# A change to a kernel

A Trainium2 kernel in raw Bass. Each change is traced through the code before it is run; then its result is given, and at the end why.

## The inputs

The reference program's inputs, by name, type and shape:

~~~text
x: float32 [16, 256, 256]
ctx_1024: float32 [16, 256, 256]
L0_attn_A_log: float32 [256, 16]
L0_attn_W_delta: float32 [256, 64]
L0_attn_W_dt: float32 [64, 256]
L0_attn_b_dt: float32 [256]
L0_attn_W_B: float32 [256, 16]
L0_attn_W_C: float32 [256, 16]
L0_attn_D: float32 [256]
L0_ffn_gate_kernel: float32 [256, 64]
L0_ffn_w0: float32 [64, 256, 512]
L0_ffn_w1: float32 [64, 256, 512]
L0_ffn_wo: float32 [64, 512, 256]
~~~

## The kernel

This version passes the check below. Parts that the changes do not touch are left out, as marked.

~~~python
from contextlib import ExitStack
import concourse.bass as bass
from concourse import mybir
ALU = mybir.AluOpType
ACT = mybir.ActivationFunctionType
AX_X = mybir.AxisListType.X
F32 = mybir.dt.float32
F16 = mybir.dt.float16
BF16 = mybir.dt.bfloat16
I32 = mybir.dt.int32
U32 = mybir.dt.uint32
P = 128
B, L, D = 16, 256, 256
N = 16
R = 64
E, F = 64, 512
DC = D // P
FC = F // P
TOK = B * L
TT = TOK // P
NP = B // 2
PT = 2 * L
# ... lines 23 to 26 left out
SW = L // SEG
LAG = 3
STEPS = L + LAG * (SEG - 1)
BLK = 8
BR = L // BLK
assert SEG * B == P and BLK * B == P
WRING = 4
UNROLL = 16
MT = E + 2 * TOK // P
SPAN = 2 * MT
# ... lines 37 to 40 left out
    for stage in stages:
        with ExitStack() as K.ctx:
            stage(K)
def settle(eng):
    eng.nop(nofuse=True)
# ... lines 46 to 77 left out
def refined_scales(dve, nc, sem, count, mv, var, rstd, nmr):
# ... lines 79 to 83 left out
    nc.vector.tensor_tensor(t, t, var[:, :], ALU.mult).then_inc(sem, 1)
    dve.wait_ge(sem, count + 3)
    nc.vector.tensor_scalar(t, t, -0.5, 1.5, ALU.mult, ALU.add).then_inc(sem, 1)
    dve.wait_ge(sem, count + 4)
    nc.vector.tensor_tensor(r, r, t, ALU.mult).then_inc(sem, 1)
    dve.wait_ge(sem, count + 5)
    nc.vector.scalar_tensor_tensor(out=t, in0=mv[:, :, 0], scalar=-1.0, in1=r, op0=ALU.mult,
                                   op1=ALU.mult).then_inc(sem, 1)
def load_and_constants(K):
    nc, sem = K.nc, K.sem
# ... lines 94 to 99 left out
    x_in = [sem(f"x_in{g}") for g in range(NP)]
    st = sem("ln1_stats")
# ... lines 102 to 107 left out
    def _(sp):
        for g in range(NP):
            sp.dma_start(K.x[:, g * PTT:(g + 1) * PTT, :],
                         K.x_dram[g * PT:(g + 1) * PT, :].rearrange("(t p) d -> p t d", p=P)).then_inc(x_in[g], 16)
# ... lines 112 to 129 left out
    def _(dve):
        for g in range(NP):
            dve.wait_ge(x_in[g], 16)
# ... lines 133 to 135 left out
        nc.vector.tensor_scalar(var[:, :], mv[:, :, 1], EPS, None, ALU.add).then_inc(st, 1)
# ... lines 137 to 139 left out
        nc.vector.tensor_scalar(K.a_neg[:, :, :], K.a_neg[:, :, :], -1.0, None, ALU.mult).then_inc(consts, 1)
    @block.gpsimd
    def _(pool):
        nc.gpsimd.memset(K.ident[:, :], 0.0).then_inc(ident0, 1)
        nc.gpsimd.memset(K.bc_sel[:, :, :], 0.0).then_inc(sel0, 1)
        pool.wait_ge(ident0, 1)
        nc.gpsimd.affine_select(out=K.ident[:, :], in_=K.ident[:, :], compare_op=ALU.not_equal, fill=1.0, base=0,
                                pattern=[[-1, P]], channel_multiplier=1).then_inc(consts, 1)
        for q in range(3):
            pool.wait_ge(sel0, q + 1)
            nc.gpsimd.affine_select(out=K.bc_sel[:, :, :], in_=K.bc_sel[:, :, :], compare_op=ALU.not_equal,
                                    fill=1.0, base=-2 * N * q, pattern=[[-1, 2 * N], [0, P]],
                                    channel_multiplier=1).then_inc(sel0, 1)
def prepare(K):
    nc, sem = K.nc, K.sem
    with ExitStack() as c:
        sb = lambda name, shape, dt=F32: c.enter_context(nc.sbuf_tensor(name, shape, dt))
        ps = lambda name, shape: c.enter_context(nc.psum_tensor(name, shape, F32))
        xn = [sb(f"pr_xn{u}", [P, PTT, D]) for u in range(2)]
        low = sb("pr_low", [R, PT])
# ... lines 160 to 168 left out
        xt_ps = [ps(f"pr_xt{u}", [P, DC, PT]) for u in range(2)]
# ... lines 170 to 173 left out
        turned = sem("pr_turned")
# ... lines 175 to 181 left out
        s_hi, s_rest, s_mid, s_lo, s_midc = (sem("pr_" + x) for x in ("hi", "rst", "mid", "lo", "midc"))
        block = c.enter_context(nc.Block())
        @block.vector
        def _(dve):
            start(dve, xt_ok, s_rest, s_lo, d_max, d_abs, d_u, d_c)
            def take_turned(p, u):
                dve.wait_ge(turned, after(p))
                settle(dve)
                nc.vector.tensor_copy(K.xt[:, :, bass.ds(p * PT, PT)], xt_ps[u][:, :, :]).then_inc(xt_ok, 1)
            def pair(q, u):
# ... lines 192 to 207 left out
                nc.vector.scalar_tensor_tensor(out=az[:, :, :], in0=z_sb[:, :, :], scalar=-1.0, in1=z_sb[:, :, :],
                                               op0=ALU.mult, op1=ALU.max).then_inc(d_abs, 1)
# ... lines 210 to 212 left out
                nc.vector.tensor_scalar(uz[:, :, :], ez[:, :, :], 1.0, None, ALU.add).then_inc(d_u, 1)
                dve.wait_ge(d_u, after(p))
                dve.wait_ge(p_s, after(p - 1))
                nc.vector.scalar_tensor_tensor(out=cz[:, :, :], in0=uz[:, :, :], scalar=-1.0, in1=ez[:, :, :],
                                               op0=ALU.add, op1=ALU.subtract).then_inc(d_c, 1)
# ... lines 218 to 220 left out
        def _(act):
            start(act, norm, low_ok, s_hi, s_mid, s_midc, z_ok, a_exp, a_ln)
            nc.scalar.preload_act_table_set("natural_log_exp_and_others")
            def normalize(p, u):
                act.wait_ge(turned, after(p - 2))
# ... lines 226 to 232 left out
            def pair(q, u):
# ... lines 234 to 237 left out
                nc.scalar.activation(low[:, :], low_ps[0:R, :], ACT.Copy).then_inc(low_ok, 1)
                act.wait_ge(bc_mm, after(p))
                settle(act)
                nc.scalar.activation(K.bc3[0:2 * N, cols], bc_ps[0:2 * N, :], ACT.Copy).then_inc(s_hi, 1)
# ... lines 242 to 246 left out
                nc.scalar.activation(mid[:, :], rest[:, :], ACT.Copy).then_inc(s_mid, 1)
# ... lines 248 to 255 left out
                nc.scalar.activation(K.bc3[2 * N:4 * N, cols], mid[:, :], ACT.Copy).then_inc(s_midc, 1)
# ... lines 257 to 266 left out
        def _(pool):
            start(pool, p_s, p_delta, p_dx)
            def pair(q, u):
# ... lines 270 to 278 left out
                nc.gpsimd.tensor_tensor(K.delta[:, :, cols], K.delta[:, :, cols], mz[:, :, :],
                                        ALU.add).then_inc(p_delta, 1)
# ... lines 281 to 283 left out
                nc.gpsimd.tensor_tensor(K.dx[:, :, cols], K.delta[:, :, cols], K.xt[:, :, cols],
                                        ALU.mult).then_inc(p_dx, 1)
            over_pairs(pool, pair)
        @block.tensor
        def _(pe):
            start(pe, turned, low_mm, bc_mm, z_mm)
            def turn(p, u):
# ... lines 291 to 296 left out
                m.then_inc(turned, 1)
# ... lines 298 to 322 left out
def scan_states(K):
    nc, sem = K.nc, K.sem
    S = N * DC
# ... lines 326 to 329 left out
    with ExitStack() as c:
        sb = lambda name, shape, dt=F32: c.enter_context(nc.sbuf_tensor(name, shape, dt))
        ps = lambda name, shape: c.enter_context(nc.psum_tensor(name, shape, F32))
# ... lines 333 to 358 left out
        def _(act):
            act.sem_inc(b_ok, AHEAD)
            act.sem_inc(y_out, 1)
            act.wait_ge(da0, 2)
            def copy_b(p, n):
                act.wait_ge(spread, p * N + n + 1)
                act.wait_ge(u_ok, done(p, n, BRING, N))
                nc.scalar.activation(b_sb[n % BRING][:, :], b_ps[n % 2][:, :], ACT.Copy).then_inc(b_ok, 1)
            def take_y(p):
                act.wait_ge(summed, done(p, S - 1))
                settle(act)
                nc.scalar.activation(K.delta[:, :, bass.ds(p * PT, PT)], y_ps[:, :, :], ACT.Copy).then_inc(y_out, 1)
# ... lines 371 to 391 left out
        def _(pool):
            pool.sem_inc(u_ok, AHEAD)
            with pool.Fori(0, NP) as p:
                for n in range(N):
# ... lines 396 to 398 left out
                    nc.gpsimd.tensor_tensor(u_sb[n % URING][:, :, :], K.dx[:, :, bass.ds(p * PT, PT)],
                                            over_chunks(b_sb[n % BRING]), ALU.mult).then_inc(u_ok, 1)
        @block.vector
        def _(dve):
            for i in range(2):
                nc.vector.memset(da_ps[i][:, :], 0.0).then_inc(da0, 1)
            for dh in range(DC):
                nc.vector.tensor_scalar(diag[:, dh, :], K.ident[:, :], K.d_skip[:, dh:dh + 1], None,
                                        ALU.mult).then_inc(diag_ok, 1)
            dve.sem_inc(h_ok, AHEAD)
            dve.sem_inc(hc_ok, AHEAD)
            def scans(p, n):
                dve.wait_ge(u_ok, done(p, n, unit=N))
                dve.wait_ge(hc_ok, done(p, n, HRING, N))
                for dh in range(DC):
                    dve.wait_ge(da_ok, p * S + n * DC + dh + 1)
                    nc.vector.tensor_tensor_scan(h_sb[n % HRING][:, dh, :], da_ps[dh][:, :], u_sb[n % URING][:, dh, :],
                                                 0.0, ALU.mult, ALU.add).then_inc(h_ok, 1)
            def times_c(p, n):
# ... lines 418 to 420 left out
                nc.vector.tensor_tensor(hc_sb[n % RING][:, :, :], h_sb[n % HRING][:, :, :], over_chunks(c_ps[n % 2]),
                                        ALU.mult).then_inc(hc_ok, 1)
# ... lines 423 to 434 left out
        def _(pe):
            pe.sem_inc(summed, AHEAD)
# ... lines 437 to 468 left out
def distances(K):
    nc, sem = K.nc, K.sem
    with ExitStack() as c:
        sb = lambda name, shape, dt=F32: c.enter_context(nc.sbuf_tensor(name, shape, dt))
        ps = lambda name, shape: c.enter_context(nc.psum_tensor(name, shape, F32))
# ... lines 474 to 495 left out
        set_up = sem("di_set_up")
# ... lines 497 to 505 left out
        K.wave_in = sem("wave_in")
# ... lines 507 to 509 left out
        def _(sp):
# ... lines 511 to 517 left out
            sp.wait_ge(set_up, 2)
# ... lines 519 to 528 left out
        def _(pool):
            start(pool, yt_ok, sq2_ok)
            def copy_y(q, u):
# ... lines 532 to 534 left out
                nc.gpsimd.tensor_copy(yt[u], K.delta[:, :, bass.ds(p * PT, PT)]).then_inc(yt_ok, 1)
            def pair(q, u):
# ... lines 537 to 539 left out
                nc.gpsimd.tensor_tensor(sq2[u][:, :], sq[u][:, 0, :], sq[u][:, 1, :], ALU.add).then_inc(sq2_ok, 1)
# ... lines 541 to 544 left out
            nc.gpsimd.memset(ones[:, :], 1.0).then_inc(set_up, 1)
            nc.gpsimd.memset(K.wave[:, :], 0.0).then_inc(set_up, 1)
            over_pairs(pool, pair)
        @block.vector
        def _(dve):
            start(dve, x_ok, ct_ok)
            def pair(q, u):
# ... lines 552 to 554 left out
                nc.vector.tensor_tensor(x_rows(p), x_rows(p), y_ps[:, :, :], ALU.add).then_inc(x_ok, 1)
# ... lines 556 to 559 left out
                nc.vector.tensor_scalar(var[:, :], mv[:, :, 1], EPS, None, ALU.add).then_inc(stt, 1)
# ... lines 561 to 565 left out
                nc.vector.tensor_scalar(ct_sb[u][:, :, :], ct_ps[:, :, :], -2.0, None, ALU.mult).then_inc(ct_ok, 1)
            over_pairs(dve, pair)
        @block.scalar
        def _(act):
            start(act, aa_ok, root, s_ok, st_ok, sq_ok, d_ok)
            for u in range(2):
                act.sem_inc(stored[u], 16)
# ... lines 573 to 589 left out
            def pair(q, u):
# ... lines 591 to 593 left out
                nc.scalar.activation(st_sb[u], st_ps[:, :, :], ACT.Copy).then_inc(st_ok, 1)
# ... lines 595 to 610 left out
        def _(pe):
# ... lines 612 to 651 left out
            pe.wait_ge(set_up, 1)
            over_pairs(pe, pair)
def wave(K):
    nc, sem = K.nc, K.sem
    with ExitStack() as c:
        sb = lambda name, shape, dt=F32: c.enter_context(nc.sbuf_tensor(name, shape, dt))
# ... lines 658 to 666 left out
        set_up = sem("wv_set_up")
# ... lines 668 to 674 left out
        K.code_in = sem("code_in")
        block = c.enter_context(nc.Block())
        @block.gpsimd
        def _(pool):
# ... lines 679 to 682 left out
            nc.gpsimd.affine_select(out=shift[:, :], in_=shift[:, :], compare_op=ALU.not_equal, fill=1.0, base=B,
                                    pattern=[[-1, P]], channel_multiplier=1).then_inc(set_up, 1)
            nc.gpsimd.memset(edge_big[0:B, :], BIG).then_inc(set_up, 1)
            nc.gpsimd.memset(first[0:B, :], 0.0).then_inc(set_up, 1)
# ... lines 687 to 697 left out
        def _(dve):
            nc.vector.memset(r[:, 0, :], BIG).then_inc(m_ok, 1)
            nc.vector.memset(r[:, 1:LAG + 1, 0:1], BIG).then_inc(edge_ok, LAG)
            dve.wait_ge(set_up, 3)
# ... lines 702 to 711 left out
            for t in range(STEPS):
# ... lines 713 to 721 left out
                nc.vector.tensor_tensor_scan(r[:, t + 1, 1:SW + 1], m_sb[:, t % MR, :],
                                             K.wave[:, t * SW:(t + 1) * SW], first_left, ALU.min,
                                             ALU.add).then_inc(r_ok, 1)
# ... lines 725 to 734 left out
        def _(act):
# ... lines 736 to 740 left out
            act.wait_ge(set_up, 3)
# ... lines 742 to 748 left out
        def _(pe):
            pe.wait_ge(set_up, 3)
# ... lines 751 to 755 left out
def trace_back(K):
    nc, sem = K.nc, K.sem
    with ExitStack() as c:
        sb = lambda name, shape, dt=F32: c.enter_context(nc.sbuf_tensor(name, shape, dt))
        up = sb("tb_up", [P, BR, L], F16)
# ... lines 761 to 772 left out
        entry = sb("tb_entry", [P, 1])
# ... lines 774 to 779 left out
        hi = sb("tb_hi", [P, BR])
        lo = sb("tb_lo", [P, BR])
# ... lines 782 to 785 left out
        raw, set_up = sem("tb_raw"), sem("tb_set_up")
        cx_in = sem("tb_cx_in")
        st = sem("tb_steps")
        gathered = sem("tb_gathered")
        shifted = sem("tb_shifted")
        turned = sem("tb_turned")
# ... lines 792 to 802 left out
        def _(pool):
# ... lines 804 to 806 left out
            nc.gpsimd.affine_select(out=shift[:, :], in_=shift[:, :], compare_op=ALU.not_equal, fill=1.0, base=-B,
                                    pattern=[[-1, P]], channel_multiplier=1).then_inc(set_up, 1)
            nc.gpsimd.affine_select(out=entry0[:, :], in_=entry0[:, :], compare_op=ALU.is_ge, fill=0.0,
                                    base=-B * (BLK - 1), pattern=[[0, 1]], channel_multiplier=1).then_inc(set_up, 1)
            nc.gpsimd.iota(col[:, :], [[1, L]], base=0, channel_multiplier=0,
                           allow_small_or_imprecise_dtypes=True).then_inc(set_up, 1)
            nc.gpsimd.iota(col_up[:, :], [[2, L]], base=0, channel_multiplier=0,
                           allow_small_or_imprecise_dtypes=True).then_inc(set_up, 1)
            nc.gpsimd.iota(col_dg[:, :], [[2, L]], base=-1, channel_multiplier=0,
                           allow_small_or_imprecise_dtypes=True).then_inc(set_up, 1)
            nc.gpsimd.iota(maps[1][:, :], [[1, L + 2]], base=-2, channel_multiplier=0,
                           allow_small_or_imprecise_dtypes=True).then_inc(set_up, 1)
            nc.gpsimd.memset(maps[0][:, 0:2], 0.0).then_inc(set_up, 1)
        @block.vector
        def _(dve):
            n = [0]
            def did(ins):
                n[0] += 1
                ins.then_inc(st, 1)
                return n[0]
            view = lambda a: K.codes[:, :, :, a, :].rearrange("p s i j -> p i s j")
            to = lambda x: x[:, :, :].rearrange("p i (s j) -> p i s j", j=SW)
            dve.wait_ge(set_up, 7)
# ... lines 830 to 879 left out
            nc.vector.tensor_copy(lo[:, :], ex_i[:, :]).then_inc(gathered, 1)
            dve.wait_ge(turned, 2)
# ... lines 882 to 887 left out
        def _(pe):
            pe.wait_ge(set_up, 1)
# ... lines 890 to 893 left out
            nc.tensor.transpose(hi_ps[0:BR, 0:P], hi[:, :], K.ident[:, :]).then_inc(turned, 1)
            nc.tensor.transpose(lo_ps[0:BR, 0:P], lo[:, :], K.ident[:, :]).then_inc(turned, 1)
def expand(K):
    nc, sem = K.nc, K.sem
    with ExitStack() as c:
        sb = lambda name, shape, dt=F32: c.enter_context(nc.sbuf_tensor(name, shape, dt))
        ps = lambda name, shape: c.enter_context(nc.psum_tensor(name, shape, F32))
# ... lines 901 to 905 left out
        on = [sb(f"ex_on{u}", [P, 2, L]) for u in range(2)]
# ... lines 907 to 917 left out
        xt_ps = [ps(f"ex_xt_ps{u}", [P, DC, L]) for u in range(2)]
# ... lines 919 to 935 left out
        def _(sp):
            for u in range(4):
                sp.sem_inc(xn_out[u], 16)
# ... lines 939 to 950 left out
        def _(pool):
            nc.gpsimd.iota(col[:, :], [[1, L]], base=0, channel_multiplier=0,
                           allow_small_or_imprecise_dtypes=True).then_inc(col_ok, 1)
            start(pool, both)
            with pool.Fori(0, B // 2) as q:
                for u in range(2):
                    b = q * 2 + u
                    pool.wait_ge(sides, after(b))
                    nc.gpsimd.tensor_tensor(left[u][:, :, :], left[u][:, :, :], right[u][:, :, :],
                                            ALU.mult).then_inc(both, 1)
        @block.vector
        def _(dve):
            start(dve, x_ok, xt_ok, kept, mask)
            dve.wait_ge(col_ok, 1)
            nc.vector.tensor_scalar(hi1[:, :, :], K.hi[:, :, :], 1.0, None, ALU.add).then_inc(ends_ok, 1)
            nc.vector.tensor_scalar(lo1[:, :, :], K.lo[:, :, :], -1.0, 1.0, ALU.mult, ALU.add).then_inc(ends_ok, 1)
# ... lines 967 to 970 left out
            def add(b, u):
# ... lines 972 to 974 left out
                nc.vector.tensor_tensor(rows, rows, e_ps[u][:, :, :], ALU.add).then_inc(x_ok, 1)
# ... lines 976 to 993 left out
            nc.vector.tensor_scalar(var[:, :], mv[:, :, 1], EPS, None, ALU.add).then_inc(stt, 1)
            dve.wait_ge(root, 1)
            refined_scales(dve, nc, stt, 2, mv, var, rstd, nmr)
            def take_turned(b, u):
                dve.wait_ge(t_ok, after(b))
                dve.wait_ge(l_mm, after(b - 2))
                nc.vector.tensor_copy(xt[u][:, :, :], xt_ps[u][:, :, :]).then_inc(xt_ok, 1)
# ... lines 1001 to 1016 left out
            def keep(b, u):
# ... lines 1018 to 1021 left out
                nc.vector.tensor_copy(K.top_at[:, :, bass.ds(b * 2, 2)], by_choice(most_at[u])).then_inc(kept, 1)
# ... lines 1023 to 1032 left out
        def _(act):
# ... lines 1034 to 1058 left out
            def batch(q, u4):
# ... lines 1060 to 1064 left out
                nc.scalar.activation(logits[u][:, :, :], l_ps[u][:, 0:2, 0:E], ACT.Copy).then_inc(l_ok, 1)
# ... lines 1066 to 1070 left out
        def _(pe):
# ... lines 1072 to 1091 left out
            def batch(q, u4):
# ... lines 1093 to 1097 left out
                for t in range(2):
                    for c_ in range(DC):
                        m = nc.tensor.matmul(l_ps[u][:, t, 0:E], xt[u][:, c_, t * P:(t + 1) * P],
                                             K.gate[:, c_, :], start=(c_ == 0), stop=(c_ == DC - 1))
# ... lines 1102 to 1104 left out
def route(K):
    nc, sem = K.nc, K.sem
    MG = 8
    groups = 2 * TT // MG
    with ExitStack() as c:
# ... lines 1110 to 1118 stand in the diff
        hot = [sb(f"ro_hot{i}", [P, E, TT]) for i in range(2)]
        chosen = sb("ro_chosen", [P, E, TT], BF16)
        going = sb("ro_going", [P, E, TT], BF16)
        upto = sb("ro_upto", [P, E, TT], BF16)
        picked = [sb(f"ro_picked{i}", [P, E, TT]) for i in range(2)]
        first = sb("ro_first", [P, E, TT])
        count = sb("ro_count", [P, E], I32)
        up = sb("ro_up", [P, E], I32)
        tiles = sb("ro_tiles", [P, E])
# ... lines 1128 to 1135 stand in the diff
        lo = sb("ro_lo", [P, 2 * TT])
        gap = sb("ro_gap", [P, TT])
# ... lines 1138 to 1145 stand in the diff
        table_ps = ps("ro_table", [P, 512])
        set_up, raw = sem("ro_set_up"), sem("ro_raw")
        st = sem("ro_steps")
        sums = sem("ro_sums")
        exp_ok = sem("ro_exp_ok")
# ... lines 1151 to 1153 left out
        entered_ok = sem("ro_entered_ok")
        used = sem("ro_used")
        entry_ok = sem("ro_entry_ok")
        block = c.enter_context(nc.Block())
        @block.gpsimd
        def _(pool):
            nc.gpsimd.memset(later[:, :], 0.0).then_inc(raw, 1)
            nc.gpsimd.memset(ones[:, :], 1.0).then_inc(set_up, 1)
# ... lines 1162 to 1173 stand in the diff
            nc.gpsimd.affine_select(out=later[:, :], in_=later[:, :], compare_op=ALU.is_gt, fill=-1.0, base=0,
                                    pattern=[[1, P]], channel_multiplier=-1).then_inc(set_up, 1)
            pool.wait_ge(entry_ok, 1)
            for k in range(groups):
                pool.wait_ge(marks, 2 * k + 1)
                if k >= 2:
# ... lines 1180 to 1186 stand in the diff
            nc.scalar.activation(ex[:, :], gap[:, :], ACT.Exp).then_inc(exp_ok, 1)
        @block.vector
        def _(dve):
            n = [0]
            def did(ins):
# ... lines 1192 to 1198 stand in the diff
                did(nc.vector.tensor_tensor(hot[i][:, :, :], over_tiles(expert[:, :], E),
                                            K.top_at[:, i:i + 1, :].broadcast_to([P, E, TT]), ALU.is_equal))
            dve.wait_ge(st, n[0])
            did(nc.vector.tensor_tensor(chosen[:, :, :], hot[0][:, :, :], hot[1][:, :, :], ALU.add))
            dve.wait_ge(st, n[0])
            flat = lambda x: x[:, :, :].rearrange("p e t -> p (e t)")
            nc.vector.tensor_tensor_scan(flat(upto), flat(going), flat(chosen), 0.0, ALU.mult,
                                         ALU.add).then_inc(sums, 1)
# ... lines 1207 to 1211 left out
            did(nc.vector.tensor_tensor(K.weight[:, 1, :], ex[:, :], K.weight[:, 0, :], ALU.mult))
            dve.wait_ge(ranks, 1)
            did(nc.vector.tensor_scalar(count[:, :], count_ps[:, 0:E], float(P - 1), None, ALU.add))
            dve.wait_ge(st, n[0])
            did(nc.vector.tensor_scalar(up[:, :], count[:, :], P.bit_length() - 1, None, ALU.arith_shift_right))
            dve.wait_ge(st, n[0])
            did(nc.vector.tensor_scalar(tiles[:, :], up[:, :], 1.0, None, ALU.max))
            dve.wait_ge(st, n[0])
            did(nc.vector.tensor_tensor_scan(ends[:, :], one[:, :], tiles[:, :], 0.0, ALU.mult, ALU.add))
# ... lines 1221 to 1226 stand in the diff
            did(nc.vector.tensor_scalar(start_at[:, :], start_at[:, :], float(P), None, ALU.mult))
            dve.wait_ge(st, n[0])
            for g in range(4):
                did(nc.vector.tensor_tensor(first[:, g * GE:(g + 1) * GE, :], rank_ps[g][:, :, :],
                                            over_tiles(start_at[:, g * GE:(g + 1) * GE], GE), ALU.add))
            dve.wait_ge(st, n[0])
            for i in range(2):
                did(nc.vector.tensor_tensor(picked[i][:, :, :], hot[i][:, :, :], first[:, :, :], ALU.mult))
            dve.wait_ge(st, n[0])
            for i in range(2):
                did(nc.vector.tensor_reduce(pos[:, i, :], picked[i][:, :, :].rearrange("p e t -> p t e"), AX_X,
                                            ALU.add))
            dve.wait_ge(st, n[0])
            did(nc.vector.tensor_copy(pos_i[:, :, :], pos[:, :, :]))
            dve.wait_ge(st, n[0])
# ... lines 1242 to 1252 stand in the diff
                [P, MG, n])
            places = lambda n: place[:, 0:n].rearrange("p (a j) -> p a j", a=1).broadcast_to([P, MG, n])
            dve.sem_inc(entry_ok, 1)
# ... lines 1256 to 1274 stand in the diff
            for g in range(4):
                es = slice(g * GE, (g + 1) * GE)
                nc.tensor.matmul(rank_ps[g][:, :, :], ones[:, :], upto[:, es, :], start=True, stop=False)
                m = nc.tensor.matmul(rank_ps[g][:, :, :], later[:, :], chosen[:, es, :], start=False, stop=True)
            m.then_inc(ranks, 1)
            for k in range(groups):
# ... lines 1281 to 1287 stand in the diff
    one = lambda w: w[bass.ds(e, 1), :, :].rearrange("a (c p) f -> p (a c) f", p=P)
    for w, dram in zip(K.w[r], (K.w0_dram, K.w1_dram, K.wo_dram)):
        sp.dma_start(w[:, :, :], one(dram)).then_inc(K.w_in[r], 16)
def experts(K):
    nc, sem = K.nc, K.sem
# ... lines 1293 to 1311 stand in the diff
        silu_ok = sem("mo_silu_ok")
# ... lines 1313 to 1323 stand in the diff
                for r in range(WRING):
                    _, end = span(sp, (q - 1) * WRING + r)
                    sp.wait_ge(down_mm, end * FC + FC)
                    settle(sp)
# ... lines 1328 to 1366 stand in the diff
                for i in range(2):
                    for c_ in range(DC):
                        ins = nc.tensor.matmul(h_ps[m][:, i * P:(i + 1) * P], K.w[r][i][:, c_, m * P:(m + 1) * P],
                                               xt[:, c_, :], start=(c_ == 0), stop=(c_ == DC - 1))
                ins.then_inc(up_mm, 1)
            def down(g, r, m):
                pe.wait_ge(inter_ok, g * FC + (FC + m + 1))
                if m == 0:
                    pe.wait_ge(o_ok, g + 1)
# ... lines 1376 to 1378 left out
            with pe.Fori(0, E // UNROLL) as q:
                next_span = span(pe, q * UNROLL)
                for i in range(UNROLL):
                    r = i % WRING
                    first, end = next_span
                    pe.wait_ge(K.w_in[r], q * (UNROLL // WRING * 48) + (i // WRING + 1) * 48)
                    settle(pe)
                    with pe.Fori(first, end) as g:
# ... lines 1387 to 1389 left out
                        if i + 1 < UNROLL:
                            next_span = span(pe, q * UNROLL + i + 1)
                        up(g, r, 2)
                        down(g, r, 0)
                        up(g, r, 3)
                        down(g, r, 1)
                        turn(g + 1)
                        down(g, r, 2)
# ... lines 1398 to 1421 stand in the diff
                    nc.vector.tensor_tensor(inter[m][:, :], silu[m][:, :], h_ps[m][:, P:2 * P],
# ... lines 1423 to 1436 stand in the diff
    with ExitStack() as c:
        got = [[c.enter_context(nc.sbuf_tensor(f"co_got{u}_{i}", [P, G, D], F32)) for i in range(2)]
               for u in range(RING)]
        got_in = [sem(f"co_got_in{u}") for u in range(RING)]
# ... lines 1441 to 1443 left out
        rows = lambda k, first=0: bass.ds(first + k * G * P, G * P)
# ... lines 1445 to 1454 left out
        def _(dve):
            for k in range(TT // G):
                u = k % RING
                dve.wait_ge(got_in[u], k // RING * 32 + 32)
                for i in range(2):
                    if i:
                        dve.wait_ge(added, k * 2 * G + G)
                    for g in range(G):
                        t = k * G + g
                        nc.vector.scalar_tensor_tensor(out=K.x[:, t, :], in0=got[u][i][:, g, :],
                                                       scalar=K.weight[:, i, t:t + 1], in1=K.x[:, t, :],
                                                       op0=ALU.mult, op1=ALU.add).then_inc(added, 1)
# ... lines 1467 to 1473 left out
def build(nc, x, ctx_in, a_log, w_delta, w_dt, b_dt, w_b, w_c, d_skip, gate, w0, w1, wo, out):
    K = Chip()
    K.nc = nc
    with ExitStack() as ctx:
        K.ctx = ctx
        sb = lambda name, shape, dt=F32: ctx.enter_context(nc.sbuf_tensor(name, shape, dt))
# ... lines 1480 to 1486 stand in the diff
        K.w_b_dram, K.w_c_dram, K.d_skip_dram, K.gate_dram = w_b, w_c, d_skip, gate
        K.w0_dram, K.w1_dram, K.wo_dram = w0, w1, wo
        K.out_dram = out.rearrange("b l d -> (b l) d")
        K.x = sb("x", [P, TT, D])
        K.ident = sb("ident", [P, P])
        K.gate = sb("gate", [P, DC, E])
        K.hi = sb("hi", [P, 2, B])
        K.lo = sb("lo", [P, 2, B])
        K.codes = sb("codes", [P, SEG, BR, 2, SW], F16)
        K.cx = K.codes[:, :, :, :, :].rearrange("p s i a j -> p (s i a j)").bitcast(F32).rearrange(
            "p (t d) -> p t d", d=D)
        with ExitStack() as c_wave:
            K.wave = c_wave.enter_context(nc.sbuf_tensor("wave", [P, STEPS * SW], F32))
            with ExitStack() as ssm:
# ... lines 1501 to 1514 left out
                K.bc_sel = spare[0:6 * N, TOK:TOK + 2 * N * P].rearrange("p (m q) -> p m q", q=P)
# ... lines 1516 to 1518 left out
        sb3 = lambda name, shape, dt=F32: ctx.enter_context(nc.sbuf_tensor(name, shape, dt))
        K.w = [[sb3(f"w0_{r}", [P, DC, F]), sb3(f"w1_{r}", [P, DC, F]), sb3(f"wo_{r}", [P, FC, D])]
               for r in range(WRING)]
        K.w_in = [K.sem(f"w_in{r}") for r in range(WRING)]
        K.top = sb3("top", [P, 2, TT])
# ... lines 1524 to 1531 stand in the diff
        'L0_attn_W_C', 'L0_attn_D', 'L0_ffn_gate_kernel', 'L0_ffn_w0', 'L0_ffn_w1', 'L0_ffn_wo']
_OUTS = [((B, L, D), 'float32')]
def kernel(**inputs):
    import numpy as _np
# ... lines 1536 to 1551 left out
~~~

## The check

Each version is built for the chip and then run in the instruction-level simulator with its race detector on. The run must end, and the outputs must be finite and agree with the reference within bounds. A version can fail by a data race, a semaphore race, a deadlock, NaN or inf, wrong values, a read of memory that it has not written, or a refusal by the build. The simulator fills memory that was never written with NaN and refuses most reads of bytes that still belong to an earlier tile. The race detector takes semaphore waits and drains, with what follows from them, as order. Queue order serves between TensorE's matmuls and transposes, except in the row-tile case below; on another engine it does not order a compute instruction's write after an earlier compute instruction's read, whatever the distance. It also counts as data races, when nothing orders them, two engines on one PSUM bank and 32-partition quadrant, reads included; two matmuls from different row tiles of one tiling mode into one bank and quadrant; and two Pool instructions in which different Q7 cores both read or both write the same 16 partitions, the cores being counted from each operand's start partition. A wait on an engine's compute instruction covers its earlier compute instructions. Most reads of SBUF or PSUM bytes last written under another tensor's name are refused, padding included.

## Change 1, to the kernel above

~~~diff
--- before.py
+++ after.py
@@ -1110,9 +1110,9 @@
         sb = lambda name, shape, dt=F32: c.enter_context(nc.sbuf_tensor(name, shape, dt))
         ps = lambda name, shape: c.enter_context(nc.psum_tensor(name, shape, F32))
         expert = sb("ro_expert", [P, E])
-        place = sb("ro_place", [P, MT + 1])
+        place = sb("ro_place", [P, MT + 2])
         token = sb("ro_token", [P, 2, TT])
-        empty = sb("ro_empty", [P, 1])
+        empty = [sb(f"ro_empty{u}", [P, 1]) for u in range(2)]
         entry = sb("ro_entry", [P, 2 * TT])
         ones = sb("ro_ones", [P, P], BF16)
         later = sb("ro_later", [P, P], BF16)
@@ -1128,8 +1128,11 @@
         one = sb("ro_one", [P, E])
         ends = sb("ro_ends", [P, E])
         start_at = sb("ro_start", [P, E])
+        odd = sb("ro_odd", [P, 1], I32)
         hi_i = sb("ro_hi_i", [P, 2, TT], I32)
         lo_i = sb("ro_lo_i", [P, 2, TT], I32)
+        low_i = sb("ro_low_i", [P, 2, TT], I32)
+        low = sb("ro_low", [P, 2 * TT])
         pos = sb("ro_pos", [P, 2, TT])
         pos_i = sb("ro_pos_i", [P, 2, TT], I32)
         hi = sb("ro_hi", [P, 2 * TT])
@@ -1138,8 +1141,8 @@
         ex = sb("ro_exp", [P, TT])
         ex1 = sb("ro_exp1", [P, TT])
         at_lo = [sb(f"ro_at_lo{i}", [P, MG, P]) for i in range(2)]
-        at_hi = [sb(f"ro_at_hi{i}", [P, MG, MT + 1]) for i in range(2)]
-        entered = [sb(f"ro_entered{i}", [P, MG, MT + 1]) for i in range(2)]
+        at_hi = [sb(f"ro_at_hi{i}", [P, MG, MT + 2]) for i in range(2)]
+        entered = [sb(f"ro_entered{i}", [P, MG, MT + 2]) for i in range(2)]
         GE = E // 4
         rank_ps = [ps(f"ro_rank{g}", [P, GE, TT]) for g in range(4)]
         count_ps = ps("ro_count_ps", [P, 512])
@@ -1162,12 +1165,13 @@
             nc.gpsimd.memset(one[:, :], 1.0).then_inc(set_up, 1)
             nc.gpsimd.iota(expert[:, :], [[1, E]], base=0, channel_multiplier=0,
                            allow_small_or_imprecise_dtypes=True).then_inc(set_up, 1)
-            nc.gpsimd.iota(place[:, :], [[1, MT + 1]], base=0, channel_multiplier=0,
+            nc.gpsimd.iota(place[:, :], [[1, MT + 2]], base=0, channel_multiplier=0,
                            allow_small_or_imprecise_dtypes=True).then_inc(set_up, 1)
             nc.gpsimd.iota(token[:, :, :], [[TOK, 2], [P, TT]], base=-2 * TOK, channel_multiplier=1,
                            allow_small_or_imprecise_dtypes=True).then_inc(set_up, 1)
-            nc.gpsimd.iota(empty[:, :], [[1, 1]], base=2 * TOK, channel_multiplier=1,
-                           allow_small_or_imprecise_dtypes=True).then_inc(set_up, 1)
+            for u in range(2):
+                nc.gpsimd.iota(empty[u][:, :], [[1, 1]], base=2 * TOK + u * P, channel_multiplier=1,
+                               allow_small_or_imprecise_dtypes=True).then_inc(set_up, 1)
             nc.gpsimd.memset(going[:, :, :], 1.0).then_inc(raw, 1)
             pool.wait_ge(raw, 2)
             nc.gpsimd.memset(going[:, :, 0:1], 0.0).then_inc(set_up, 1)
@@ -1180,7 +1184,7 @@
                     pool.wait_ge(used, k - 1)
                 value = entry[:, k * MG:(k + 1) * MG].rearrange("p (k a) -> p k a", a=1)
                 nc.gpsimd.tensor_tensor(entered[k % 2][:, :, :], at_hi[k % 2][:, :, :],
-                                        value.broadcast_to([P, MG, MT + 1]), ALU.mult).then_inc(entered_ok, 1)
+                                        value.broadcast_to([P, MG, MT + 2]), ALU.mult).then_inc(entered_ok, 1)
         @block.scalar
         def _(act):
             act.wait_ge(gap_ok, 1)
@@ -1192,7 +1196,7 @@
                 n[0] += 1
                 ins.then_inc(st, 1)
                 return ins
-            dve.wait_ge(set_up, 8)
+            dve.wait_ge(set_up, 9)
             nc.vector.tensor_tensor(gap[:, :], K.top[:, 1, :], K.top[:, 0, :], ALU.subtract).then_inc(gap_ok, 1)
             over_tiles = lambda x, n: x.rearrange("p (e a) -> p e a", a=1).broadcast_to([P, n, TT])
             for i in range(2):
@@ -1221,6 +1225,12 @@
             dve.wait_ge(st, n[0])
             did(nc.vector.tensor_tensor(start_at[:, :], ends[:, :], tiles[:, :], ALU.subtract))
             dve.wait_ge(st, n[0])
+            did(nc.vector.tensor_copy(odd[:, :], ends[:, E - 1:E]))
+            dve.wait_ge(st, n[0])
+            did(nc.vector.tensor_scalar(odd[:, :], odd[:, :], 1, None, ALU.bitwise_and))
+            dve.wait_ge(st, n[0])
+            did(nc.vector.tensor_tensor(ends[:, E - 1:E], ends[:, E - 1:E], odd[:, :], ALU.add))
+            dve.wait_ge(st, n[0])
             did(nc.vector.scalar_tensor_tensor(out=K.span[:, :], in0=ends[:, :], scalar=float(SPAN), in1=start_at[:, :],
                                                op0=ALU.mult, op1=ALU.add))
             dve.wait_ge(st, n[0])
@@ -1242,11 +1252,13 @@
             did(nc.vector.tensor_scalar(hi_i[:, :, :], pos_i[:, :, :], P.bit_length() - 1, None,
                                         ALU.arith_shift_right))
             did(nc.vector.tensor_scalar(lo_i[:, :, :], pos_i[:, :, :], P - 1, None, ALU.bitwise_and))
+            did(nc.vector.tensor_scalar(low_i[:, :, :], pos_i[:, :, :], 2 * P - 1, None, ALU.bitwise_and))
             dve.wait_ge(st, n[0])
             did(nc.vector.tensor_copy(hi[:, :], hi_i[:, :, :].rearrange("p s t -> p (s t)")))
             did(nc.vector.tensor_copy(lo[:, :], lo_i[:, :, :].rearrange("p s t -> p (s t)")))
-            dve.wait_ge(st, n[0])
-            did(nc.vector.tensor_tensor(entry[:, :], token[:, :, :].rearrange("p s t -> p (s t)"), lo[:, :],
+            did(nc.vector.tensor_copy(low[:, :], low_i[:, :, :].rearrange("p s t -> p (s t)")))
+            dve.wait_ge(st, n[0])
+            did(nc.vector.tensor_tensor(entry[:, :], token[:, :, :].rearrange("p s t -> p (s t)"), low[:, :],
                                         ALU.subtract))
             dve.wait_ge(st, n[0])
             marks_of = lambda x, k, n: x[:, k * MG:(k + 1) * MG].rearrange("p (k a) -> p k a", a=1).broadcast_to(
@@ -1256,19 +1268,22 @@
             for k in range(groups):
                 if k >= 2:
                     dve.wait_ge(entered_ok, k - 1)
-                nc.vector.tensor_tensor(at_hi[k % 2][:, :, :], places(MT + 1), marks_of(hi, k, MT + 1),
+                nc.vector.tensor_tensor(at_hi[k % 2][:, :, :], places(MT + 2), marks_of(hi, k, MT + 2),
                                         ALU.is_equal).then_inc(marks, 1)
                 if k >= 2:
                     dve.wait_ge(used, k - 1)
                 nc.vector.tensor_tensor(at_lo[k % 2][:, :, :], places(P), marks_of(lo, k, P),
                                         ALU.is_equal).then_inc(marks, 1)
             dve.wait_ge(used, groups)
-            did(nc.vector.tensor_scalar(K.choice[:, :], table_ps[:, 0:MT + 1], empty[:, :], None, ALU.add))
+            by_tile = lambda x, u: x.rearrange("p (g u) -> p g u", u=2)[:, :, u]
+            for u in range(2):
+                did(nc.vector.tensor_scalar(by_tile(K.choice[:, :], u), by_tile(table_ps[:, 0:MT + 2], u),
+                                            empty[u][:, :], None, ALU.add))
             dve.wait_ge(st, n[0])
             did(nc.vector.tensor_scalar(K.table[:, :], K.choice[:, :], TOK - 1, None, ALU.bitwise_and))
         @block.tensor
         def _(pe):
-            pe.wait_ge(set_up, 8)
+            pe.wait_ge(set_up, 9)
             pe.wait_ge(sums, 1)
             nc.tensor.matmul(count_ps[:, 0:E], ones[:, :], upto[:, :, TT - 1:TT].rearrange("p e a -> p (e a)"),
                              start=True, stop=True)
@@ -1281,7 +1296,7 @@
                 pe.wait_ge(marks, 2 * k + 2)
                 pe.wait_ge(entered_ok, k + 1)
                 for i in range(MG):
-                    m = nc.tensor.matmul(table_ps[:, 0:MT + 1], at_lo[k % 2][:, i, :], entered[k % 2][:, i, :],
+                    m = nc.tensor.matmul(table_ps[:, 0:MT + 2], at_lo[k % 2][:, i, :], entered[k % 2][:, i, :],
                                          start=(k == 0 and i == 0), stop=(k == groups - 1 and i == MG - 1))
                 m.then_inc(used, 1)
 def load_weights(K, sp, e, r):
@@ -1293,19 +1308,21 @@
     with ExitStack() as c:
         sb = lambda name, shape, dt=F32: c.enter_context(nc.sbuf_tensor(name, shape, dt))
         ps = lambda name, shape: c.enter_context(nc.psum_tensor(name, shape, F32))
-        index = sb("mo_index", [P, 1], I32)
-        index_ok = sem("mo_index_ok")
-        to = sb("mo_to", [P, 1], I32)
-        to_ok = sem("mo_to_ok")
-        xg = sb("mo_xg", [P, D])
+        index = [sb(f"mo_index{u}", [P, 1], I32) for u in range(2)]
+        to = [sb(f"mo_to{u}", [P, 1], I32) for u in range(2)]
+        xg = [sb(f"mo_xg{u}", [P, D]) for u in range(2)]
+        xs = sb("mo_xs", [P, D])
         xt = sb("mo_xt", [P, DC, P])
         silu = [sb(f"mo_silu{m}", [P, P]) for m in range(FC)]
         inter = [sb(f"mo_inter{m}", [P, P]) for m in range(FC)]
-        o_sb = sb("mo_o", [P, D])
+        o_sb = [sb(f"mo_o{u}", [P, D]) for u in range(2)]
         h_ps = [ps(f"mo_h{m}", [P, 512]) for m in range(FC)]
         xt_ps = ps("mo_xt_ps", [P, 512])
         o_ps = ps("mo_o_ps", [P, 512])
-        x_in = sem("mo_x_in")
+        index_ok = sem("mo_index_ok")
+        to_ok = sem("mo_to_ok")
+        x_in = [sem(f"mo_x_in{u}") for u in range(2)]
+        staged = sem("mo_staged")
         turned = sem("mo_turned")
         xt_ok = sem("mo_xt_ok")
         up_mm = sem("mo_up")
@@ -1313,11 +1330,18 @@
         inter_ok = sem("mo_inter_ok")
         down_mm = sem("mo_down")
         o_ok = sem("mo_o_ok")
-        o_out = sem("mo_o_out")
+        o_out = [sem(f"mo_o_out{u}") for u in range(2)]
         block = c.enter_context(nc.Block())
         def span(eng, e):
             packed = eng.value_load(K.span[0:1, bass.ds(e, 1)], min_val=SPAN, max_val=MT * SPAN + MT)
             return packed % SPAN, packed // SPAN
+        def pairs(eng):
+            packed = eng.value_load(K.span[0:1, E - 1:E], min_val=2 * SPAN, max_val=MT * SPAN + MT)
+            return packed // (2 * SPAN)
+        def over_tiles(eng, n, body):
+            with eng.Fori(0, n) as q:
+                for u in range(2):
+                    body(q, u)
         @block.sync
         def _(sp):
             with sp.Fori(1, E // WRING) as q:
@@ -1328,39 +1352,41 @@
                     load_weights(K, sp, q * WRING + r, r)
         @block.gpsimd
         def _(pool):
-            _, end = span(pool, E - 1)
-            def gather(g):
-                pool.wait_ge(turned, g + 1)
+            n = pairs(pool)
+            def gather(g, u):
                 settle(pool)
-                nc.gpsimd.tensor_copy(index[:, :], K.table[:, bass.ds(g, 1)]).then_inc(index_ok, 1)
+                nc.gpsimd.tensor_copy(index[u][:, :], K.table[:, bass.ds(g, 1)]).then_inc(index_ok, 1)
                 pool.wait_ge(index_ok, g + 1)
                 settle(pool)
-                nc.gpsimd.indirect_dma_start(xg[:, :], None, K.xn_dram[:, :],
-                                             bass.IndirectOffsetOnAxis(ap=index[:, :], axis=0)).then_inc(x_in, 16)
-            def scatter(g):
+                nc.gpsimd.indirect_dma_start(xg[u][:, :], None, K.xn_dram[:, :],
+                                             bass.IndirectOffsetOnAxis(ap=index[u][:, :], axis=0)).then_inc(x_in[u], 16)
+            def scatter(g, u):
                 pool.wait_ge(o_ok, g + 2)
                 settle(pool)
-                nc.gpsimd.tensor_copy(to[:, :], K.choice[:, bass.ds(g, 1)]).then_inc(to_ok, 1)
+                nc.gpsimd.tensor_copy(to[u][:, :], K.choice[:, bass.ds(g, 1)]).then_inc(to_ok, 1)
                 pool.wait_ge(to_ok, g + 1)
                 settle(pool)
-                nc.gpsimd.indirect_dma_start(K.outs_dram[:, :], bass.IndirectOffsetOnAxis(ap=to[:, :], axis=0),
-                                             o_sb[:, :], None).then_inc(o_out, 16)
-            gather(0)
-            gather(1)
-            with pool.Fori(2, end + 1) as g:
-                gather(g)
-                scatter(g - 2)
-            scatter(end - 1)
-            pool.wait_ge(o_out, end * 16)
+                nc.gpsimd.indirect_dma_start(K.outs_dram[:, :], bass.IndirectOffsetOnAxis(ap=to[u][:, :], axis=0),
+                                             o_sb[u][:, :], None).then_inc(o_out[u], 16)
+            def tile(q, u):
+                g = q * 2 + u
+                pool.wait_ge(staged, g + 1)
+                gather(g + 2, u)
+                scatter(g, u)
+            gather(0, 0)
+            gather(1, 1)
+            over_tiles(pool, n, tile)
+            for u in range(2):
+                pool.wait_ge(o_out[u], n * 16)
+            pool.wait_ge(x_in[1], n * 16 + 16)
             settle(pool)
         @block.tensor
         def _(pe):
             pe.sem_inc(down_mm, FC)
-            pe.sem_inc(turned, 1)
             def turn(g):
-                pe.wait_ge(x_in, g * 16 + 16)
+                pe.wait_ge(staged, g + 1)
                 for c_ in range(DC):
-                    m = nc.tensor.transpose(xt_ps[:, c_ * P:(c_ + 1) * P], xg[:, c_ * P:(c_ + 1) * P], K.ident[:, :])
+                    m = nc.tensor.transpose(xt_ps[:, c_ * P:(c_ + 1) * P], xs[:, c_ * P:(c_ + 1) * P], K.ident[:, :])
                 m.then_inc(turned, 1)
             def up(g, r, m):
                 pe.wait_ge(inter_ok, g * FC + (m + 1))
@@ -1398,24 +1424,35 @@
                         down(g, r, 3)
         @block.scalar
         def _(act):
+            def stage(g, turns, landed, u):
+                act.wait_ge(x_in[u], landed)
+                if turns is not None:
+                    act.wait_ge(turned, turns)
+                settle(act)
+                nc.scalar.activation(xs[:, :], xg[u][:, :], ACT.Copy).then_inc(staged, 1)
             def activate(g, m):
                 act.wait_ge(up_mm, g * FC + (m + 1))
                 act.wait_ge(inter_ok, g * FC + (m + 1))
                 nc.scalar.activation(silu[m][:, :], h_ps[m][:, 0:P], ACT.Silu).then_inc(silu_ok, 1)
-            nc.scalar.preload_act_table(ACT.Silu)
-            _, end = span(act, E - 1)
-            with act.Fori(0, end) as g:
+            def tile(q, u):
+                g = q * 2 + u
+                stage(g + 1, g + 1, (q + u) * 16 + 16, 1 - u)
                 for m in range(FC):
                     activate(g, m)
+            nc.scalar.preload_act_table(ACT.Silu)
+            n = pairs(act)
+            stage(0, None, 16, 0)
+            over_tiles(act, n, tile)
         @block.vector
         def _(dve):
             dve.sem_inc(inter_ok, FC)
             dve.sem_inc(o_ok, 1)
             def take_turned(g):
-                dve.wait_ge(turned, g + 2)
+                dve.wait_ge(turned, g + 1)
                 nc.vector.tensor_copy(xt[:, :, :], xt_ps[:, 0:D].rearrange("p (c t) -> p c t", c=DC)
                                       ).then_inc(xt_ok, 1)
-            def tile(g):
+            def tile(q, u):
+                g = q * 2 + u
                 for m in range(FC):
                     dve.wait_ge(silu_ok, g * FC + (m + 1))
                     dve.wait_ge(down_mm, g * FC + (m + 1))
@@ -1423,14 +1460,16 @@
                                             ALU.mult).then_inc(inter_ok, 1)
                 take_turned(g + 1)
                 dve.wait_ge(down_mm, g * FC + 2 * FC)
-                if not isinstance(g, int):
-                    dve.wait_ge(o_out, g * 16)
-                nc.vector.tensor_copy(o_sb[:, :], o_ps[:, 0:D]).then_inc(o_ok, 1)
+                if not isinstance(q, int):
+                    dve.wait_ge(o_out[u], q * 16)
+                nc.vector.tensor_copy(o_sb[u][:, :], o_ps[:, 0:D]).then_inc(o_ok, 1)
             take_turned(0)
-            _, end = span(dve, E - 1)
-            tile(0)
-            with dve.Fori(1, end) as g:
-                tile(g)
+            n = pairs(dve)
+            for u in range(2):
+                tile(0, u)
+            with dve.Fori(1, n) as q:
+                for u in range(2):
+                    tile(q, u)
 def combine(K):
     nc, sem = K.nc, K.sem
     RING, G = 4, 4
@@ -1480,7 +1519,7 @@
         K.sem = lambda name: ctx.enter_context(nc.semaphore(name))
         K.dist_dram = nc.dram_tensor("dist", (B, L, L), F32, kind="Internal").ap()
         K.xn_dram = nc.dram_tensor("xn", (TOK, D), F32, kind="Internal").ap()
-        K.outs_dram = nc.dram_tensor("outs", (2 * TOK + P, D), F32, kind="Internal").ap()
+        K.outs_dram = nc.dram_tensor("outs", (2 * TOK + 2 * P, D), F32, kind="Internal").ap()
         K.x_dram = x.rearrange("b l d -> (b l) d")
         K.ctx_dram = ctx_in
         K.a_log_dram, K.w_delta_dram, K.w_dt_dram, K.b_dt_dram = a_log, w_delta, w_dt, b_dt
@@ -1524,8 +1563,8 @@
         K.top_at = sb3("top_at", [P, 2, TT])
         K.weight = sb3("weight", [P, 2, TT])
         K.span = sb3("span", [P, E], I32)
-        K.choice = sb3("choice", [P, MT + 1], I32)
-        K.table = sb3("table", [P, MT + 1], I32)
+        K.choice = sb3("choice", [P, MT + 2], I32)
+        K.table = sb3("table", [P, MT + 2], I32)
         run(K, expand)
         run(K, route, experts, combine)
 _INS = ['x', 'ctx_1024', 'L0_attn_A_log', 'L0_attn_W_delta', 'L0_attn_W_dt', 'L0_attn_b_dt', 'L0_attn_W_B',
~~~

### Trace

1. The diff, in order.
- Route buffers: `place`, `at_hi`, `entered` grow to MT+2 = 130 columns (MT = 64 + 64 = 128). `empty` becomes two tensors; `odd`, `low_i`, `low` are new.
- Pool: `place` iota of 130, two `empty` iotas (bases 8192 and 8320), a wider `entered` multiply.
- Vector: `set_up` 8 → 9, the last `ends` rounded to even, `entry` subtracts `low` (pos & 255), `choice` written in two strided halves.
- Tensor: `set_up` 9, the table matmul is 130 wide.
- Experts: `index`, `to`, `xg`, `o_sb`, `x_in`, `o_out` doubled; `xs` and `staged` new; `turned` loses its initial 1; Pool, Scalar and Vector loop over pairs.
- `outs_dram` gains 128 rows; `K.choice` and `K.table` get 130 columns.

2. Does `set_up` reach 9? Pool increments it for `ones`, `one`, `expert`, `place`, `token`, two `empty`, `going[..0:1]` and `later`: nine. Both waits ask for the total.

3. Rounding. `start_at` reads `ends` and is waited on before `ends[:, E-1:E]` is rewritten. `odd` is copied to I32, masked in place and added, with a `st` wait after each. Mixing fp32 and int32 inputs is within the Vector engine, which converts integer operands to fp32 internally (the Trainium skill, VectorE perf modes). The masked operand is I32, like `pos_i`. Can the total overflow MT? With k nonempty experts the sum is at most 64 + 64 − k/128 < 128, so 127, and 128 after rounding. `start_at` for expert 63 keeps its old value, so its span gains one all-empty tile.

4. Decoding. `packed // (2*SPAN)` = (ends·256 + start)//512; ends is even and start < 256, giving ends/2 exactly. With ends = 128 and start = 127: 32895//512 = 64. The bound for n is (32768+128)//512 = 64, so g ≤ 127 and g+2 ≤ 129, inside 130 columns.

5. Table values. For pos 300: hi = 2, lo = 44, low = 44, u = 0; the sum is token − 8192 − 44 + 8192 + 44 = token. For pos 400: hi = 3, lo = 16, low = 144, u = 1; −144 + 128 + 16 = 0, so again token. Empty slots get 8192 + 128u + p, at most 8447, which fits 2·TOK + 256 rows. `table` masks to 0..4095, valid rows of `xn`. `by_tile` yields 65 columns per u, and both halves are written before `K.table` reads them behind the `st` wait. Matmul writes all 130 columns first; 520 bytes fit one bank.

6. Space. Persistent tensors sum to about 115.3 KiB (x 32, codes 32, weights 48 and small ones). Route sums to about 82 KiB. Together about 197 KiB against roughly 208, beyond 5 KiB of the limit. Experts adds only 3 KiB to a small scope; PSUM stays at six banks.

7. Gather side. `gather(0,0)` and `gather(1,1)` start. Scalar `stage(0, None, 16, 0)` waits x_in[0] ≥ 16, copies to `xs`, staged = 1. Pool tile 0 waits staged ≥ 1, then rewrites index[0] and xg[0]. Is the DMA still reading index[0]? staged ≥ 1 follows from the landed x_in[0], so no. `index_ok` counts gathers 0, 1, 2 in order, so `g + 1` is right. Only one gather per semaphore is in flight, so partial increments cannot mix.

8. Landed counts. At (q, u=0), stage 2q+1 uses buffer 1 and 16q+16, its (q+1)th gather. At u=1, stage 2q+2 uses buffer 0 and 16(q+1)+16, its (q+2)th. Middle q=5, u=1: stage 12, 112 = 7 gathers (0,2,…,12). Last: stage 2n on buffer 0 needs n+1 gathers, which Pool issues. Pool's closing wait on x_in[1] at 16n+16 covers gather 2n+1; Scalar covers the other.

9. `xs` and `turned`. turn(g) waits staged ≥ g+1 and raises turned to g+1. `stage(g+1, g+1, …)` waits turned ≥ g+1, so `xs` is read before being overwritten. `take_turned(g)` waits g+1, one lower, matching the removed increment. Its write of `xt` follows turn(g+1), which follows `up(g, r, 3)` on the TensorE queue, where matmuls finish in program order. The reuse of `xt_ps` rests on an `xt_ok` wait in lines left out and unchanged.

10. Scatter side. o_ok starts at 1; tile g raises it to g+2, which scatter(g) awaits. Vector tile (q,u) waits o_out[u] ≥ 16q before rewriting o_sb[u]; for q=0 nothing was issued. That same chain, through o_ok, frees to[u] before its rewrite. Final waits are 16n per parity, n scatters each.

11. Are two scatters in flight writing the same DRAM row? The old wait on the single `o_out` serialised consecutive scatters; now scatter(g) and scatter(g+1) may overlap. Real rows are unique, and the dump rows of even and odd tiles differ by 128. scatter(g+2), which shares dump rows with scatter(g), is behind o_out[u]. Only a check that ignored the actual rows of the indirect destination could object.

12. Deadlock? For trip g, Scalar stage(g+1) needs gather(g+1), issued in Pool tile g−1 before scatter(g−1), hence after scatter(g−2), which needs tile g−2 only. It also needs turn(g), which TensorE issues in trip g−1 before `down(g-1, r, 2)`. turn(g) needs stage(g), from Scalar trip g−1. Every dependency points backwards. At the end, turn(2n) finds stage(2n), and take_turned(2n) finds it too.

13. Scalar tables: Copy is in every set as filler (the Trainium skill, ScalarE: Activation LUTs), so staging after the Silu preload needs no other set. Copying xg to xs is SBUF to SBUF, legal. The `act.wait_ge` pair in `stage` ends in `settle`.

14. Weighing. Counts, parities, bounds and reuse all agree. The riskiest new access is the pair of overlapping scatters into `outs_dram`; it is closed by `base=2 * TOK + u * P` with the per-parity `dve.wait_ge(o_out[u], q * 16)`. The forecast is a pass, with residual doubt about how indirect writes are compared.

Verdict before the run: it passes the check (chance of passing: 82 in 100).

### Result

The version passed the check. It also gave the right result on a Trainium2 chip.

## Why change 1 passed

A near version failed with a data race:

~~~text
RaceCondition: Single-core race (core 0)
WRITE(outs) without proper synchronization with prior op WRITE(outs) that updates mo_o_out0 to 32, but this WRITE only waited on mo_o_out0 >= 16. Both are SDMA packets (numbered per (queue, engine) ring, over the whole run, in the order their producers registered them): prior is packet #7 on SWDGE queue 0 (qPoolDynamic) engine 15; current is packet #9 on SWDGE queue 0 (qPoolDynamic) engine 15: same ring (engine 15), but no packet from #7 up to (not including) #9 carries DMB or WB, and a bit on the later packet itself orders nothing before it. Remedy: DMB or WB on the earlier packet (or one bet [cut]
[cut]
~~~

From that version to this one (the hunks that bear on the fault; one other is left out):

~~~diff
--- before.py
+++ after.py
@@ -1113,5 +1113,5 @@
         place = sb("ro_place", [P, MT + 2])
         token = sb("ro_token", [P, 2, TT])
-        empty = sb("ro_empty", [P, 1])
+        empty = [sb(f"ro_empty{u}", [P, 1]) for u in range(2)]
         entry = sb("ro_entry", [P, 2 * TT])
         ones = sb("ro_ones", [P, P], BF16)
@@ -1132,4 +1132,6 @@
         hi_i = sb("ro_hi_i", [P, 2, TT], I32)
         lo_i = sb("ro_lo_i", [P, 2, TT], I32)
+        low_i = sb("ro_low_i", [P, 2, TT], I32)
+        low = sb("ro_low", [P, 2 * TT])
         pos = sb("ro_pos", [P, 2, TT])
         pos_i = sb("ro_pos_i", [P, 2, TT], I32)
@@ -1168,6 +1170,7 @@
             nc.gpsimd.iota(token[:, :, :], [[TOK, 2], [P, TT]], base=-2 * TOK, channel_multiplier=1,
                            allow_small_or_imprecise_dtypes=True).then_inc(set_up, 1)
-            nc.gpsimd.iota(empty[:, :], [[1, 1]], base=2 * TOK, channel_multiplier=1,
-                           allow_small_or_imprecise_dtypes=True).then_inc(set_up, 1)
+            for u in range(2):
+                nc.gpsimd.iota(empty[u][:, :], [[1, 1]], base=2 * TOK + u * P, channel_multiplier=1,
+                               allow_small_or_imprecise_dtypes=True).then_inc(set_up, 1)
             nc.gpsimd.memset(going[:, :, :], 1.0).then_inc(raw, 1)
             pool.wait_ge(raw, 2)
@@ -1250,9 +1253,11 @@
                                         ALU.arith_shift_right))
             did(nc.vector.tensor_scalar(lo_i[:, :, :], pos_i[:, :, :], P - 1, None, ALU.bitwise_and))
+            did(nc.vector.tensor_scalar(low_i[:, :, :], pos_i[:, :, :], 2 * P - 1, None, ALU.bitwise_and))
             dve.wait_ge(st, n[0])
             did(nc.vector.tensor_copy(hi[:, :], hi_i[:, :, :].rearrange("p s t -> p (s t)")))
             did(nc.vector.tensor_copy(lo[:, :], lo_i[:, :, :].rearrange("p s t -> p (s t)")))
-            dve.wait_ge(st, n[0])
-            did(nc.vector.tensor_tensor(entry[:, :], token[:, :, :].rearrange("p s t -> p (s t)"), lo[:, :],
+            did(nc.vector.tensor_copy(low[:, :], low_i[:, :, :].rearrange("p s t -> p (s t)")))
+            dve.wait_ge(st, n[0])
+            did(nc.vector.tensor_tensor(entry[:, :], token[:, :, :].rearrange("p s t -> p (s t)"), low[:, :],
                                         ALU.subtract))
             dve.wait_ge(st, n[0])
@@ -1271,10 +1276,13 @@
                                         ALU.is_equal).then_inc(marks, 1)
             dve.wait_ge(used, groups)
-            did(nc.vector.tensor_scalar(K.choice[:, :], table_ps[:, 0:MT + 2], empty[:, :], None, ALU.add))
+            by_tile = lambda x, u: x.rearrange("p (g u) -> p g u", u=2)[:, :, u]
+            for u in range(2):
+                did(nc.vector.tensor_scalar(by_tile(K.choice[:, :], u), by_tile(table_ps[:, 0:MT + 2], u),
+                                            empty[u][:, :], None, ALU.add))
             dve.wait_ge(st, n[0])
             did(nc.vector.tensor_scalar(K.table[:, :], K.choice[:, :], TOK - 1, None, ALU.bitwise_and))
         @block.tensor
         def _(pe):
-            pe.wait_ge(set_up, 8)
+            pe.wait_ge(set_up, 9)
             pe.wait_ge(sums, 1)
             nc.tensor.matmul(count_ps[:, 0:E], ones[:, :], upto[:, :, TT - 1:TT].rearrange("p e a -> p (e a)"),
@@ -1512,5 +1520,5 @@
         K.dist_dram = nc.dram_tensor("dist", (B, L, L), F32, kind="Internal").ap()
         K.xn_dram = nc.dram_tensor("xn", (TOK, D), F32, kind="Internal").ap()
-        K.outs_dram = nc.dram_tensor("outs", (2 * TOK + P, D), F32, kind="Internal").ap()
+        K.outs_dram = nc.dram_tensor("outs", (2 * TOK + 2 * P, D), F32, kind="Internal").ap()
         K.x_dram = x.rearrange("b l d -> (b l) d")
         K.ctx_dram = ctx_in
~~~

The change halves the ordering between scatters. The old Vector wait on one `o_out` made each scatter follow the one before it. Now `dve.wait_ge(o_out[u], q * 16)` orders a scatter only after the scatter two tiles earlier, so neighbours may be in flight together, both writing `K.outs_dram`. Real tokens have distinct rows, but empty slots all point at dump rows.

What keeps it right is `base=2 * TOK + u * P`, with `by_tile` adding `empty[u]` to the tiles of parity u. Even tiles dump into rows 8192 to 8319, odd tiles into 8320 to 8447. Subtracting `low` (`2 * P - 1`) keeps occupied slots exact, and `outs_dram` gains the rows.

The near version had one `empty`, so all tiles shared dump rows. Its message names two writes of `outs`: the earlier raises `mo_o_out0` to 32, the later had waited only for 16. These are likely scatter(2) and scatter(3): tile (1, 0) waits `o_out[0]` at 16, which covers scatter(0) only. The message gives the rule: sharing a ring without a barrier does not order one write after another. The Trainium skill on DMA agrees that two DMAs through one engine are not ordered.

The trace in hindsight. The forecast was right. Step 11 decided it: it asked whether two scatters in flight can meet on a DRAM row and closed this with the dump rows split by parity, the exact difference from the near version. Step 10 supplied the wait that orders equal parities.

One index in step 9 is off: the `xt` write of `take_turned(g)` follows turn(g), not turn(g+1); the sentence holds for `take_turned(g + 1)`, and its conclusion stands. One part of step 9 rested on left-out lines: reuse of `xt_ps` "rests on an `xt_ok` wait in lines left out". Printed lines already close it: `down(g, r, 0)` waits for `inter_ok` at g·4 + 5, a multiply of Vector tile g, queued after `take_turned(g)`, and `turn(g + 1)` comes later.

The result settles the doubt over indirect writes: overlapping scatters to different rows were accepted.

To carry over. When a scatter's completion semaphore is split per buffer, list the scatters that may now overlap and check that their destination rows differ, filler rows for empty slots included; sharing a queue does not order them.
